# A change to a kernel

A Trainium2 kernel in raw Bass for eight cores. Each change is traced through the code before it is run; then its result is given, and at the end why.

## The inputs

From the reference program:

~~~python
kernel_name = 'mk_seq_postln_d1_jaxref_1024_e2a92d'
~~~

The reference program's inputs, by name, type and shape, before any split over the cores:

~~~text
L0_attn_x: float32 [1, 16384, 1024]
L0_attn_time_mix_k: float32 [1, 1, 1024]
L0_attn_time_mix_v: float32 [1, 1, 1024]
L0_attn_time_mix_r: float32 [1, 1, 1024]
L0_attn_time_decay: float32 [16, 64]
L0_attn_time_first: float32 [16, 64]
L0_attn_Wk: float32 [1024, 1024]
L0_attn_Wv: float32 [1024, 1024]
L0_attn_Wr: float32 [1024, 1024]
L0_attn_Wo: float32 [1024, 1024]
L0_attn_ln_g: float32 [1024]
L0_attn_ln_b: float32 [1024]
L0_ffn_gate_w: float32 [8, 1024]
L0_ffn_w_up: float32 [8, 2048, 1024]
L0_ffn_w_down: float32 [8, 1024, 2048]
L0_ffn_expert_bias: float32 [8]
~~~

## The kernel

This version passes the check below. Parts that the changes do not touch are left out, as marked.

~~~python
import contextlib
import numpy as np
import concourse.bass as bass
import concourse.mybir as mybir
from concourse.bass_utils import run_bass_kernel_spmd
F32 = mybir.dt.float32
BF16 = mybir.dt.bfloat16
I32 = mybir.dt.int32
U8 = mybir.dt.uint8
AF = mybir.ActivationFunctionType
ALU = mybir.AluOpType
AX = mybir.AxisListType
NCORES = 8
C = 1024
KC = 8
TC = 2048
WARM = 512
TT = 512
NT = 1 + TC // TT
NE = 8
HID = 2048
HC = HID // 128
LN_EPS = 1e-5
NEG = -1e30
NSUB = TC // 128
# ... lines 26 to 31 stand in the diff
ORDER = [0] + [u for i in range(1, SPLIT) for u in (i, SPLIT + i - 1)]
NLIST = len(ORDER)
assert sorted(ORDER) == list(range(NPAIR))
FIRST = [2 * _n for _n in range(NLIST + 1)]
SET = [int(u >= SPLIT) for u in ORDER]
TURN = [u - SPLIT * int(u >= SPLIT) for u in ORDER]
CST = {}
# ... lines 39 to 45 stand in the diff
CSTW = _n
class Signal:
    def __init__(self, sem, known):
        self.sem = sem
# ... lines 50 to 52 left out
    def up(self, *event, step=1):
        self.n += step
        self.found[event] = self.n
        return self.sem, step
    def at(self, *event):
# ... lines 58 to 73 stand in the diff
    xr_d = nc.dram_tensor("xr", [TC, C], F32, kind="ExternalInput").ap()
    wk_d = nc.dram_tensor("wk", [128, KC * C], F32, kind="ExternalInput").ap()
    wv_d = nc.dram_tensor("wv", [128, KC * C], F32, kind="ExternalInput").ap()
    wr_d = nc.dram_tensor("wr", [128, KC * C], F32, kind="ExternalInput").ap()
    wo_d = nc.dram_tensor("wo", [128, KC * C], F32, kind="ExternalInput").ap()
    wx_d = nc.dram_tensor("wx", [NE * 16 * 128, QE // 4], F32, kind="ExternalInput").ap()
# ... lines 80 to 86 stand in the diff
    with st:
        def sb(name, shape, dt):
            return st.enter_context(nc.sbuf_tensor(name, shape, dt))
        W8 = sb("W8", [128, NSLOT * QE * 2], U8)
        XTN = KC * (TT + 1)
        F8 = sb("F8", [128, 4 * XTN + 6 * 8192 + 4096], U8)
        CONST = sb("CONST", [128, CSTW], F32)
# ... lines 94 to 96 left out
        SMALL = sb("SMALL", [128, 96], F32)
        MASK1 = sb("MASK1", [128, NSUB * NE], BF16)
        MASK2 = sb("MASK2", [128, NSUB * NE], BF16)
        PRE = sb("PRE", [128, 32], BF16)
        CUM = sb("CUM", [128, NE], BF16)
# ... lines 102 to 109 stand in the diff
        WW2 = sb("WW2", [128, NSUB], F32)
        RT = sb("RT", [128, 320], F32)
        EX = sb("EX", [128, 112], F32)
        TOK = sb("TOK", [128, 128], F32)
# ... lines 114 to 120 stand in the diff
            return CONST[:, lo + a:(hi if b is None else lo + b)]
        TRI = CONSTB[:, 0:128]
        ONEB = CONSTB[:, 128:256]
        IDB = CONSTB[:, 256:384]
        IDF = c("ident")
        SL = 2 * QE
        SLOT = [W8[:, i * SL:(i + 1) * SL].bitcast(BF16) for i in range(NSLOT)]
        WKT, WVT, WRT, WOT = [w.rearrange("p (k m) -> p k m", k=KC) for w in SLOT[0:4]]
        O = W8[:, 4 * SL:4 * SL + 8192].bitcast(BF16).rearrange("p (k t) -> p k t", k=KC)
        OSQ = W8[:, 4 * SL + 8192:5 * SL].bitcast(BF16).rearrange("p (k t) -> p k t", k=KC)
        ACCG = W8[:, 4 * SL:4 * SL + 4096].bitcast(F32)
        ACCB = W8[:, 4 * SL + 4096:4 * SL + 8192].bitcast(F32)
        MEANW = W8[:, 4 * SL + 8192:4 * SL + 12288].bitcast(F32)
        ONES = W8[:, 4 * SL + 12288:4 * SL + 12800].bitcast(F32)
# ... lines 135 to 140 stand in the diff
        XT = F8[:, 0:4 * XTN].bitcast(F32).rearrange("p (k t) -> p k t", k=KC)
        MK, MV, MR = [[F8[:, 4 * XTN + (2 * i + b) * 8192:4 * XTN + (2 * i + b + 1) * 8192].bitcast(BF16)
# ... lines 143 to 154 stand in the diff
        U = [st.enter_context(nc.psum_tensor(f"U{i}", [128, 1024], F32)) for i in range(4)]
        P = [U[i // 2][:, (i % 2) * 512:(i % 2) * 512 + 512] for i in range(8)]
        PB = [p.bitcast(BF16) for p in P]
        sg = {s: Signal(st.enter_context(nc.semaphore(s)), known and known[s]) for s in SIGNALS}
# ... lines 159 to 165 stand in the diff
            return sg[name].up(*event)
        V, S, T_, G, SY = nc.vector, nc.scalar, nc.tensor, nc.gpsimd, nc.sync
        blk = st.enter_context(nc.Block())
        LAST = NT - 1
        @blk.tensor
        def _(eng):
            def wait(name, *event):
                eng.wait_ge(sg[name].sem, sg[name].at(*event))
            def project(bank, w, x, mc):
                for kc in range(KC):
                    ins = T_.matmul(P[bank], w[:, kc, mc * 128:(mc + 1) * 128], x[:, kc, :],
                                    start=(kc == 0), stop=(kc == KC - 1))
                return ins
            def gate_round(t, m, bank):
                j, half = divmod(m, 2)
                wait("a_x1", t, j)
                for i in range(4):
                    k = half * 4 + i
                    ins = T_.transpose(P[bank][:, i * 128:(i + 1) * 128],
                                       ZX[:, j, k * 128:(k + 1) * 128], IDF)
                ins.then_inc(*up("p_round", t, m))
            def logits(t, j):
                wait("a_gt", t, 2 * j + 1)
                if t > 1 and j == 0:
                    wait("a_score", t - 1)
                    wait("v_dst", t - 1, "d")
                for k in range(KC):
                    ins = T_.matmul(P[7][:, j * 8:(j + 1) * 8], GT[:, k, :],
                                    c("gate", k * 8, k * 8 + 8),
                                    start=(k == 0), stop=(k == KC - 1))
                ins.then_inc(*up("p_logit", t, j))
            def rank(t):
                wait("v_pre", t)
                wait("a_score", t)
# ... lines 200 to 211 stand in the diff
                        wait("a_k", t - 1, KC - 2 + mc)
                    if t > 1 and mc == 0:
                        wait("v_st", t - 1, "mean")
                    project(mc % 2, WKT, MK[b], mc).then_inc(*up("p_k", t, mc))
                    if mc == 0:
                        eng.wait_ge(sem["d_wv"], 16)
# ... lines 218 to 222 left out
                    if t > 1 and mc == 0:
                        wait("v_z", t - 1, 2)
# ... lines 225 to 227 left out
                            eng.wait_ge(sem["d_wr"], 16)
# ... lines 229 to 242 left out
            def stats(t):
# ... lines 244 to 246 left out
                    eng.wait_ge(sem["d_cstb"], 16)
                for j in range(4):
                    for i, src in enumerate((O, OSQ)):
                        for kc in range(KC):
                            ins = T_.matmul(P[0][:, 2 * j + i:2 * j + i + 1],
# ... lines 252 to 254 left out
            def out_proj(t):
                if t == 1:
                    wait("v_wo", KC - 1)
                for j in range(4):
                    if j >= 2:
                        wait("v_z", t, j - 2)
                    for n in range(2):
                        for kc in range(KC):
                            ins = T_.matmul(P[2 + 2 * (j % 2) + n], O[:, kc, j * 128:(j + 1) * 128],
                                            WOT[:, kc, n * 512:(n + 1) * 512],
                                            start=(kc == 0), stop=(kc == KC - 1))
                    ins.then_inc(*up("p_wo", t, j))
            attention(0)
            wait("v_acc", "b", KC - 1)
            wait("v_set", 0)
            for n in range(2):
                T_.matmul(P[4 + n], ONES, ACCG[:, n * 512:(n + 1) * 512], start=True, stop=True)
                ins = T_.matmul(P[6 + n], ONES, ACCB[:, n * 512:(n + 1) * 512],
                                start=True, stop=True)
            ins.then_inc(*up("p_setup"))
            wait("v_wo", KC - 1)
            wait("a_cvec")
            for t in range(1, NT):
                attention(t)
# ... lines 279 to 311 stand in the diff
                q = 4 * SET[n] + quarter
                eng.wait_ge(wsem[q], 64 * (TURN[n] + 1))
                return SLOT[q]
            def up_group(n):
                cols = 256
                wait("a_xt", FIRST[n + 1] - 1)
# ... lines 318 to 329 stand in the diff
                w = weights(n, 2 + half).rearrange("p (k m) -> p k m", k=HC)
                for b in range(2):
                    blk = FIRST[n] + b
# ... lines 333 to 339 stand in the diff
            for blk in range(2):
                rows_t(blk)
            for n in range(NLIST):
                up_group(n)
                for half in range(2):
                    if n + 1 < NLIST:
                        rows_t(FIRST[n + 1] + half)
                    if half == 0:
                        wait("v_h", n, HC - 1)
                    down_half(n, half)
        @blk.vector
        def _(eng):
            def wait(name, *event):
                eng.wait_ge(sg[name].sem, sg[name].at(*event))
# ... lines 354 to 400 left out
                eng.wait_ge(sem["d_wo"], 16)
# ... lines 402 to 429 left out
                V.tensor_tensor(MSQ, MEAN, MEAN, ALU.mult).then_inc(*up("v_st", t, "sq"))
                wait("v_st", t, "sq")
                V.tensor_tensor(VAR, VAR, MSQ, ALU.subtract).then_inc(*up("v_st", t, "var"))
# ... lines 433 to 445 left out
                V.tensor_scalar(mean, s_, 1.0 / C, None, ALU.mult).then_inc(*up("v_ln", t, j, "m"))
                wait("a_sq", t, j)
                wait("v_ln", t, j, "m")
                V.tensor_tensor(sq, mean, mean, ALU.mult).then_inc(*up("v_ln", t, j, "sq"))
# ... lines 450 to 452 left out
                V.tensor_tensor(var, var, sq, ALU.subtract).then_inc(*up("v_ln", t, j, "v"))
# ... lines 454 to 462 left out
            BI, EQ, PR, B2, DD, TM, TN = [RT[:, 32 * i:32 * i + 32] for i in range(1, 8)]
# ... lines 464 to 469 left out
                V.tensor_reduce(M1, by_e(src), AX.X, ALU.max).then_inc(*up("v_mask", t, n, "max"))
# ... lines 471 to 476 left out
                V.tensor_reduce(F1, by_e(PR), AX.X, ALU.max).then_inc(*up("v_mask", t, n, "first"))
# ... lines 478 to 481 left out
            def masks(t):
                q = (t - 1) * 32
                wait("a_score", t)
                V.tensor_tensor(BI, SC, c("eb"), ALU.add).then_inc(*up("v_mask", t, "b"))
                wait("v_mask", t, "b")
                top(t, BI, MASK1[:, q:q + 32], 1)
                V.scalar_tensor_tensor(B2, MASK1[:, q:q + 32], NEG, BI, ALU.mult, ALU.add
                                       ).then_inc(*up("v_mask", t, "b2"))
                wait("v_mask", t, "b2")
                top(t, B2, MASK2[:, q:q + 32], 2)
                if t > 1:
                    wait("p_rank", t - 1)
                V.tensor_tensor(BOTH[:, :], MASK1[:, q:q + 32], MASK2[:, q:q + 32], ALU.add
                                ).then_inc(*up("v_mask", t, "both"))
                V.tensor_copy(PRE[:, 0:8], CUM[:, :]).then_inc(*up("v_mask", t, "p0"))
                wait("v_mask", t, "p0")
                for j in range(1, 5):
                    dst = PRE[:, 8 * j:8 * j + 8] if j < 4 else CUM[:, :]
                    ins = V.tensor_tensor(dst, PRE[:, 8 * j - 8:8 * j], BOTH[:, 8 * j - 8:8 * j],
                                          ALU.add)
                    if j < 4:
                        ins.then_inc(*up("v_mask", t, "p", j))
                        wait("v_mask", t, "p", j)
                    else:
                        ins.then_inc(*up("v_pre", t))
                for i, (m, ww) in enumerate(((MASK1, WW1), (MASK2, WW2))):
                    V.tensor_tensor(TM, m[:, q:q + 32], SC, ALU.mult).then_inc(*up("v_mask", t, "w", i))
                    wait("v_mask", t, "w", i)
                    V.tensor_reduce(ww[:, 4 * t - 4:4 * t], by_e(TM), AX.X, ALU.add
                                    ).then_inc(*up("v_mask", t, "ww", i))
                    wait("v_mask", t, "ww", i)
            def places(t):
                q = (t - 1) * 32
                wait("p_rank", t)
# ... lines 516 to 531 stand in the diff
                mixes(0, kc, "kv")
            wait("a_dec")
            for mc in range(KC):
                chain(0, mc)
            setup()
            for t in range(1, NT):
                for mc in range(KC):
                    chain(t, mc)
# ... lines 540 to 545 stand in the diff
                zed(t, 2)
                norm1b(t, 0)
                norm1(t, 1)
                zed(t, 3)
                norm1b(t, 1)
                norm1(t, 2)
# ... lines 552 to 565 stand in the diff
            K8 = view(RT, 0, [8, 8], [1, 8])
            V.tensor_tensor(K8, view(EX, ROWS, [1, 8], [0, 8]),
                            view(CONST, CST["k256"][0], [0, 8], [1, 8]), ALU.is_gt
                            ).then_inc(*up("v_tab", "over"))
            wait("v_tab", "over")
            V.tensor_reduce(ex(PAIRS), K8, AX.X, ALU.add).then_inc(*up("v_tab", "pairs"))
            wait("v_tab", "pairs")
            V.tensor_tensor(K8, view(EX, PAIRS, [0, 8], [1, 8]),
                            view(CONST, CST["lt"][0], [8, 8], [1, 8]), ALU.mult
                            ).then_inc(*up("v_tab", "lt"))
            wait("v_tab", "lt")
            V.tensor_reduce(ex(BEFORE), K8, AX.X, ALU.add).then_inc(*up("v_tab", "before"))
            wait("v_tab", "before")
            V.tensor_tensor(view(RT, 64, [8, 2], [1, 8]), view(EX, PAIRS, [8, 2], [1, 8]),
                            view(CONST, CST["eq"][0], [0, 2], [1, 8]), ALU.mult
                            ).then_inc(*up("v_tab", "mine"))
            wait("v_tab", "mine")
            V.tensor_reduce(ex(SEL, 2), view(RT, 64, [8, 2], [1, 8]), AX.X, ALU.add
                            ).then_inc(*up("v_tab", "sel"))
            AT, LEFT, PLACE = [ex(SEL + 2 + i, 1) for i in range(3)]
            wait("v_tab", "sel")
            V.scalar_tensor_tensor(LEFT, ex(SEL, 1), -2.0, c("j"), ALU.mult, ALU.add
                                   ).then_inc(*up("v_tab", "left"))
            V.scalar_tensor_tensor(AT, ex(SEL + 1, 1), 2.0, c("j1"), ALU.mult, ALU.add
                                   ).then_inc(*up("v_tab", "at"))
            wait("v_tab", "at")
            V.scalar_tensor_tensor(PLACE, LEFT, 0.0, AT, ALU.is_lt, ALU.mult).then_inc(*up("v_tab", "place"))
# ... lines 593 to 619 stand in the diff
            def tables():
                V.scalar_tensor_tensor(ex(BASE), ex(BEFORE), 256.0, c("e2k"), ALU.mult, ALU.subtract
                                       ).then_inc(*up("v_fin", "base"))
                wait("v_fin", "base")
            def positions(a, m, d, pi):
                V.tensor_tensor(P8, view(m, 0, [8, NSUB], [1, 8]), view(EX, BASE, [0, NSUB], [1, 8]), ALU.mult
                                ).then_inc(*up("v_fin", a, "x"))
                wait("v_fin", a, "x")
                V.tensor_reduce(RT[:, 128:128 + NSUB], P8, AX.X, ALU.add).then_inc(*up("v_fin", a, "base"))
                wait("v_fin", a, "base")
                V.tensor_tensor(pi[:, :], RT[:, 128:128 + NSUB], d[:, :], ALU.add
                                ).then_inc(*up("v_fin", a, "pos"))
                wait("v_fin", a, "pos")
            def squares(n):
# ... lines 634 to 649 stand in the diff
                    rows_out(n, b)
                if n == 4:
                    tables()
                if n == 5:
                    positions("a", MASK1, D1, PI1)
                if n == 10:
                    positions("b", MASK2, D2, PI2)
                if n == 15:
                    for i, ww in enumerate((WW1, WW2)):
                        V.tensor_tensor(ww[:, :], ww[:, :], ww[:, :], ALU.mult
                                        ).then_inc(*up("v_fin", "w2", i))
            wait("v_fin", "w2", 1)
            eng.wait_ge(sem["d_x1in"], 16)
            def col(k, i):
                return LASTS[:, k * NSUB + i:k * NSUB + i + 1]
            def sum_a(i):
                eng.wait_ge(tsem[i], 32)
                V.scalar_tensor_tensor(OUT[:, i, :], YA[:, 2 * i, :], WW1[:, i:i + 1], X1L[:, i, :],
                                       ALU.mult, ALU.add).then_inc(*up("v_z1", i))
            def sum_b(i):
                wait("v_z1", i)
                V.scalar_tensor_tensor(OUT[:, i, :], YA[:, 2 * i + 1, :], WW2[:, i:i + 1], OUT[:, i, :],
                                       ALU.mult, ALU.add, accum_out=col(0, i)
                                       ).then_inc(*up("v_z2", i))
# ... lines 674 to 702 left out
        def _(eng):
            def wait(name, *event):
                eng.wait_ge(sg[name].sem, sg[name].at(*event))
# ... lines 706 to 719 left out
            def gate_copy(t, m, bank):
                half = m % 2
                wait("p_round", t, m)
                if m >= 2:
                    wait("p_logit", t, m // 2 - 1)
                elif t > 1:
                    wait("p_logit", t - 1, 3)
                S.activation(GT[:, 4 * half:4 * half + 4, :].rearrange("p k t -> p (k t)"), P[bank],
                             AF.Copy).then_inc(*up("a_gt", t, m))
# ... lines 729 to 738 left out
                    eng.wait_ge(sem["d_x1"], 16 * 4 * (t - 1))
# ... lines 740 to 750 left out
            eng.wait_ge(sem["d_cst"], 16)
# ... lines 752 to 756 left out
            for t in range(1, NT):
# ... lines 758 to 768 left out
                wait("v_st", t, "var")
                S.activation(STD, VAR, AF.Sqrt).then_inc(*up("a_root", t, "o"))
# ... lines 771 to 773 left out
                square(t, 2)
                normal(t, 1)
                square(t, 3)
# ... lines 777 to 792 stand in the diff
                wait("p_xt", blk)
# ... lines 794 to 800 stand in the diff
            for n in range(NLIST):
                for hb in range(HC):
                    relu(n, hb)
# ... lines 804 to 820 left out
        def _(eng):
            def wait(name, *event):
                eng.wait_ge(sg[name].sem, sg[name].at(*event))
            def delta(t, kc):
                if kc == 0:
                    eng.wait_ge(sem["d_x"], 16 * (t + 1))
# ... lines 827 to 832 left out
                G.tensor_tensor(D[kc % 2], XT[:, kc, 1:TT + 1], XT[:, kc, 0:TT], ALU.subtract
                                ).then_inc(*up("g_d", t, kc))
            def residual(t, j):
                eng.wait_ge(xrsem[j], 16 * t)
# ... lines 837 to 852 stand in the diff
                    m = ORDER.index(ORDER[n] - 1)
                    wait(*(("p_up", m, 7), ("p_up", m, 15), ("p_dn", m, 1, 0), ("p_dn", m, 1, 1))[quarter])
                for k in range(4):
                    col = 16 * ORDER[n] + 4 * quarter + k
                    G.indirect_dma_start(SLOT[q][:, k * 2048:(k + 1) * 2048], None, wx_d,
                                         bass.IndirectOffsetOnAxis(WIDX[:, col:col + 1], 0),
                                         bounds_check=LAST_ROW, oob_is_err=False
                                         ).then_inc(wsem[q], 16)
            def gather(n):
                for b in range(2):
                    blk = FIRST[n] + b
                    if blk >= RING:
                        wait("p_xt", blk - RING)
                    col = 2 * ORDER[n] + b
                    G.indirect_dma_start(XG[:, blk % RING, :], None, x1_d,
# ... lines 868 to 874 stand in the diff
            for kc in range(KC):
                delta(0, kc)
            G.dma_start(WRT, wr_d.rearrange("p (k m) -> p k m", k=KC)).then_inc(sem["d_wr"], 16)
            for kc in range(KC):
                delta(1, kc)
            for t in range(1, NT):
# ... lines 881 to 907 stand in the diff
                    load(n, quarter)
            wait("p_xt", NBLK - 1)
            wait("p_up", NLIST - 1, HC - 1)
# ... lines 911 to 918 stand in the diff
                                         bass.IndirectOffsetOnAxis(pi[:, i:i + 1], 0)
                                         ).then_inc(tsem[i], 16)
            for i in range(NSUB):
                eng.wait_ge(tsem[i], 32)
        @blk.sync
        def _(eng):
            def wait(name, *event):
                eng.wait_ge(sg[name].sem, sg[name].at(*event))
            def x_load(t):
                SY.dma_start(XT, xt_d[t].rearrange("p (k t) -> p k t", k=KC)).then_inc(sem["d_x"], 16)
# ... lines 929 to 937 stand in the diff
            wait("v_mixk", 1, KC - 1)
            wait("v_mixv", 1, KC - 1)
            wait("v_mixr", 1, KC - 1)
            x_load(2)
            for t in range(1, NT):
                for j in range(4):
                    if t == 1:
                        wait("v_wo", KC - 1)
                    else:
                        wait("p_round", t - 1, 2 * j + 1)
                    r = (t - 1) * TT + j * 128
                    SY.dma_start(ZX[:, j, :], xr_d[r:r + 128, :]).then_inc(xrsem[j], 16)
                if t + 2 < NT:
                    wait("v_mixr", t + 1, KC - 1)
                    x_load(t + 2)
                for j in range(4):
                    wait("a_x1b", t, j)
# ... lines 955 to 976 stand in the diff
    nc, again = build_once(counts)
    assert counts == again
    return nc
# ... lines 980 to 984 left out
def kernel(L0_attn_x, L0_attn_time_mix_k, L0_attn_time_mix_v, L0_attn_time_mix_r,
# ... lines 986 to 989 left out
    def put(name, value):
        lo, hi = CST[name]
        cst[:, lo:hi] = value
# ... lines 993 to 1001 left out
    put("b", vec(L0_attn_ln_b))
    gate = np.asarray(L0_ffn_gate_w, np.float32)
    put("gate", gate.T.reshape(KC, 128, NE).transpose(1, 0, 2).reshape(128, KC * NE))
    put("ident", np.eye(128, dtype=np.float32))
# ... lines 1006 to 1012 stand in the diff
    put("j", np.tile(np.arange(16), NE)[:, None])
    put("j1", 1 + np.tile(np.arange(16), NE)[:, None])
    put("iota1", 1 + np.arange(NBLK)[None, :])
    put("erow", np.repeat(16 * 128 * (1 + np.arange(NE)), 16)[:, None])
# ... lines 1017 to 1025 left out
    up = np.asarray(L0_ffn_w_up, np.float32).transpose(0, 2, 1)
# ... lines 1027 to 1037 left out
    for core in range(NCORES):
        lo = core * TC - (WARM + 1)
        hi = (core + 1) * TC
# ... lines 1041 to 1052 left out
~~~

## The check

Each version is built for the chip and then run in the instruction-level simulator with its race detector on. The run must end, and the outputs must be finite and agree with the reference within bounds. A version can fail by a data race, a semaphore race, a deadlock, NaN or inf, wrong values, a read of memory that it has not written, or a refusal by the build. The simulator fills memory that was never written with NaN and refuses most reads of bytes that still belong to an earlier tile.

## Change 1, to the kernel above

~~~diff
--- before.py
+++ after.py
@@ -26,6 +26,8 @@
 QE = 8192
 NSLOT = 8
 RING = 8
+NRE = 8
+NYB = 8
 NPAIR = 23
 SPLIT = 12
 NBLK = 2 * NPAIR
@@ -39,7 +41,7 @@
 _n = 0
 for _name, _w in (("tmk", 8), ("tmv", 8), ("tmr", 8), ("td", 8), ("tf", 8), ("g", 8), ("b", 8),
                   ("gate", 64), ("ident", 128), ("eb", 32), ("pri", 32), ("ebase", 32),
-                  ("token", 16), ("k256", 8), ("lt", 64), ("eq", 8), ("j", 1), ("j1", 1),
+                  ("p", 1), ("sub", 16), ("iota", 128), ("k256", 8), ("lt", 64), ("eq", 8), ("j", 1), ("j1", 1),
                   ("iota1", NBLK), ("erow", 128), ("wrow", 16), ("e2k", 8)):
     CST[_name] = (_n, _n + _w)
     _n += _w
@@ -58,16 +60,16 @@
         return self.known[event] if self.known is not None else 1
 def view(t, first, *dims, partitions=128):
     return bass.AP(t, first, [[t.shape[1], partitions], *[list(d) for d in dims]])
-SIGNALS = ("p_k", "p_v", "p_r", "p_stat", "p_wo", "p_round", "p_logit", "p_rank", "p_setup", "p_count",
+SIGNALS = ("p_k", "p_v", "p_r", "p_stat", "p_wo", "p_round", "p_logit", "p_rank", "p_setup", "p_count", "p_tok",
            "p_up", "p_dn", "p_xt",
            "a_dec", "a_k", "a_osq", "a_cvec", "a_sq", "a_root", "a_x1b", "a_x1", "a_gt", "a_score",
            "a_relu", "a_xt", "a_ss", "a_sd", "a_out",
            "v_tm", "v_mixk", "v_mixv", "v_mixr", "v_kv", "v_scan", "v_state", "v_wkv", "v_o", "v_acc",
-           "v_wo", "v_st", "v_z", "v_ln", "v_mask", "v_pre", "v_dst", "v_tab", "v_fin", "v_h", "v_yb",
+           "v_wo", "v_st", "v_z", "v_ln", "v_mask", "v_pre", "v_dst", "v_hot", "v_tok", "v_tab", "v_fin", "v_h", "v_yb",
            "v_z1", "v_z2", "v_nm", "v_set",
-           "g_d", "g_x", "g_one")
-LOADS = ("d_cst", "d_cstb", "d_pad", "d_tok", "d_wk", "d_wv", "d_wr", "d_wo", "d_x", "d_x1", "d_sc",
-         "d_xr0", "d_xr1", "d_xr2", "d_xr3", "d_x1in", "d_out", "d_y0", "d_y1", "d_y2")
+           "g_d", "g_x")
+LOADS = ("d_cst", "d_cstb", "d_pre", "d_wk", "d_wv", "d_wr", "d_wo", "d_x", "d_x1",
+         "d_xr0", "d_xr1", "d_xr2", "d_xr3", "d_x1in", "d_out", "d_y")
 def build_once(known):
     nc = bass.Bass("TRN2", target_bir_lowering=False)
     xt_d = nc.dram_tensor("xt", [NT, 128, KC * (TT + 1)], F32, kind="ExternalInput").ap()
@@ -80,7 +82,6 @@
     cst_d = nc.dram_tensor("cst", [128, CSTW], F32, kind="ExternalInput").ap()
     cstb_d = nc.dram_tensor("cstb", [128, 384], F32, kind="ExternalInput").ap()
     out_d = nc.dram_tensor("out", [TC, C], F32, kind="ExternalOutput").ap()
-    tok_d = nc.dram_tensor("tok", [NE * TC, 1], F32, kind="Internal").ap()
     x1_d = nc.dram_tensor("x1", [TC, C], BF16, kind="Internal").ap()
     y_d = nc.dram_tensor("y", [NBLK * 128, C], BF16, kind="Internal").ap()
     st = contextlib.ExitStack()
@@ -102,8 +103,9 @@
         BOTH = sb("BOTH", [128, 32], BF16)
         D1 = sb("D1", [128, NSUB], F32)
         D2 = sb("D2", [128, NSUB], F32)
-        DI1 = sb("DI1", [128, NSUB], I32)
-        DI2 = sb("DI2", [128, NSUB], I32)
+        HILO = sb("HILO", [128, 16], F32)
+        TOKS = sb("TOKS", [128, 256], F32)
+        HIGH = sb("HIGH", [128, 8 * 128], BF16)
         PI1 = sb("PI1", [128, NSUB], I32)
         PI2 = sb("PI2", [128, NSUB], I32)
         WW1 = sb("WW1", [128, NSUB], F32)
@@ -114,7 +116,7 @@
         ONEHOT = sb("ONEHOT", [128, NBLK], F32)
         IDX = sb("IDX", [128, NBLK], I32)
         WIDX = sb("WIDX", [128, 16 * NPAIR], I32)
-        GROUP = sb("GROUP", [128, 2 * NPAIR], F32)
+        GROUP = sb("GROUP", [128, 2 * NPAIR + 1], F32)
         LASTS = sb("LASTS", [128, 6 * NSUB], F32)
         def c(name, a=0, b=None):
             lo, hi = CST[name]
@@ -135,6 +137,7 @@
         ZX = W8[:, 5 * SL:6 * SL].bitcast(F32).rearrange("p (j c) -> p j c", j=4)
         X1B = W8[:, 6 * SL:6 * SL + 8192].bitcast(BF16).rearrange("p (n c) -> p n c", n=4)
         GT = W8[:, 6 * SL + 8192:6 * SL + 12288].bitcast(F32).rearrange("p (k t) -> p k t", k=KC)
+        LOW = W8[:, 6 * SL + 12288:7 * SL].bitcast(BF16).rearrange("p (n r) -> p n r", n=8)
         WOS = W8[:, 5 * SL:7 * SL].bitcast(F32).rearrange("p (k m) -> p k m", k=KC)
         KB, KV, A, D = [[W8[:, 7 * SL + 4096 * n + 2048 * i:7 * SL + 4096 * n + 2048 * (i + 1)].bitcast(F32)
                          for i in range(2)] for n in range(4)]
@@ -143,12 +146,13 @@
                        .rearrange("p (k t) -> p k t", k=KC) for b in range(2)] for i in range(3)]
         CV = F8[:, 4 * XTN + 49152:4 * XTN + 53248].bitcast(F32)
         XG = F8[:, 0:16384].bitcast(BF16).rearrange("p (n c) -> p n c", n=RING)
-        XTT = [F8[:, 16384 + 8192 * i:24576 + 8192 * i].bitcast(BF16).rearrange("p (k t) -> p k t", k=KC)
+        XTT = [F8[:, 16384 + 4096 * i:20480 + 4096 * i].bitcast(BF16).rearrange("p (k t) -> p k t", k=KC)
                for i in range(2)]
-        HT = F8[:, 32768:49152].bitcast(BF16).rearrange("p (k t) -> p k t", k=HC)
-        RE = [F8[:, 57344 + 1024 * i:58368 + 1024 * i].bitcast(BF16) for i in range(2)]
-        YB = [F8[:, 59392 + 2048 * i:61440 + 2048 * i].bitcast(BF16) for i in range(3)]
-        JUNK = HT.rearrange("p k t -> p (k t)")
+        HT = [F8[:, 24576 + 8192 * i:32768 + 8192 * i].bitcast(BF16).rearrange("p (k t) -> p k t", k=HC)
+              for i in range(2)]
+        RE = [F8[:, 40960 + 512 * i:41472 + 512 * i].bitcast(BF16) for i in range(NRE)]
+        YB = [F8[:, 45056 + 2048 * i:47104 + 2048 * i].bitcast(BF16) for i in range(NYB)]
+        JUNK = F8[:, 40960:45056].bitcast(BF16)
         YA = W8[:, 4 * SL:8 * SL].bitcast(BF16).rearrange("p (n c) -> p n c", n=2 * NSUB)
         X1L = F8[:, 0:32768].bitcast(BF16).rearrange("p (n c) -> p n c", n=NSUB)
         OUT = W8[:, 0:4 * SL].bitcast(F32).rearrange("p (n c) -> p n c", n=NSUB)
@@ -159,7 +163,7 @@
         sem = {s: st.enter_context(nc.semaphore(s)) for s in LOADS}
         wsem = [st.enter_context(nc.semaphore(f"w{i}")) for i in range(NSLOT)]
         gsem = [st.enter_context(nc.semaphore(f"rows{s}")) for s in range(RING)]
-        ysem = [sem["d_y0"], sem["d_y1"], sem["d_y2"]]
+        ysem = [st.enter_context(nc.semaphore(f"y{i}")) for i in range(NYB)]
         tsem = [st.enter_context(nc.semaphore(f"ya{i}")) for i in range(NSUB)]
         xrsem = [sem["d_xr0"], sem["d_xr1"], sem["d_xr2"], sem["d_xr3"]]
         def up(name, *event):
@@ -200,12 +204,20 @@
                 T_.matmul(P[7][:, 64:96], TRI, BOTH[:, :], start=True, stop=False)
                 T_.matmul(P[7][:, 64:96], ONEB, PRE[:, :], start=False, stop=True
                           ).then_inc(*up("p_rank", t))
+            def tokens(t):
+                wait("v_hot", t, "s")
+                for i in range(8):
+                    ins = T_.matmul(P[1][:, 0:256], HIGH[:, i * 128:(i + 1) * 128], LOW[:, i, :],
+                                    start=(i == 0), stop=(i == 7))
+                ins.then_inc(*up("p_tok", t))
             def attention(t):
                 b = t % 2
                 for mc in range(KC):
                     if mc == 0:
                         eng.wait_ge(sem["d_wk"], 16)
                         wait("v_mixk", t, KC - 1)
+                    if t > 3 and mc == 1:
+                        wait("v_tok", t - 3)
                     if mc >= 2:
                         wait("a_k", t, mc - 2)
                     elif t > 0:
@@ -279,33 +291,40 @@
                 if t > 1:
                     logits(t - 1, 3)
                 stats(t)
+                if t > 2:
+                    tokens(t - 2)
                 out_proj(t)
             rank(LAST - 1)
             for m in range(8):
-                bank = (0, 1, 6)[m % 3]
+                bank = (0, 2, 6)[m % 3]
                 if m >= 3:
                     wait("a_gt", LAST, m - 3)
+                elif bank == 2:
+                    wait("v_z", LAST, 2)
                 elif bank == 0:
                     wait("v_st", LAST, "mean")
                 gate_round(LAST, m, bank)
                 if m in (3, 5, 7):
                     logits(LAST, m // 2 - 1)
             logits(LAST, 3)
+            tokens(LAST - 1)
             rank(LAST)
             T_.matmul(P[6][:, 0:8], ONEB, CUM[:, :], start=True, stop=True
                       ).then_inc(*up("p_count", 0))
+            wait("v_tok", LAST - 1)
+            tokens(LAST)
             wait("v_tab", "hot")
             T_.matmul(P[6][:, 16:16 + NBLK], c("erow"), ONEHOT[:, :], start=True, stop=True
                       ).then_inc(*up("p_count", 1))
-            eng.wait_ge(sem["d_tok"], 16)
+            wait("v_tab", "tok")
             T_.matmul(P[0][:, 64:64 + NBLK], TOK[:, :], ONEHOT[:, :], start=True, stop=True
                       ).then_inc(*up("p_count", 2))
             def rows_t(blk):
                 eng.wait_ge(gsem[blk % RING], 16 * (blk // RING + 1))
-                if blk >= 2:
-                    wait("a_xt", blk - 2)
+                if blk >= 1:
+                    wait("a_xt", blk - 1)
                 for k in range(KC):
-                    ins = T_.transpose(PB[2 + blk % 2][:, k * 128:(k + 1) * 128],
+                    ins = T_.transpose(PB[3][:, k * 128:(k + 1) * 128],
                                        XG[:, blk % RING, k * 128:(k + 1) * 128], IDB)
                 ins.then_inc(*up("p_xt", blk))
             def weights(n, quarter):
@@ -318,12 +337,12 @@
                 for hb in range(HC):
                     if hb % 8 == 0:
                         w = weights(n, hb // 8).rearrange("p (k m) -> p k m", k=KC)
-                    if hb >= 2:
-                        wait("a_relu", n, hb - 2)
+                    if hb >= 3:
+                        wait("a_relu", n, hb - 3)
                     elif n > 0:
-                        wait("a_relu", n - 1, HC - 2 + hb)
+                        wait("a_relu", n - 1, HC - 3 + hb)
                     for k in range(KC):
-                        ins = T_.matmul(P[hb % 2][:, 0:cols], w[:, k, (hb % 8) * 128:(hb % 8 + 1) * 128],
+                        ins = T_.matmul(P[(HC * n + hb) % 3][:, 0:cols], w[:, k, (hb % 8) * 128:(hb % 8 + 1) * 128],
                                         XTT[n % 2][:, k, 0:cols], start=(k == 0), stop=(k == KC - 1))
                     ins.then_inc(*up("p_up", n, hb))
             def down_half(n, half):
@@ -333,7 +352,7 @@
                     if half == 0 and blk >= 2:
                         wait("v_yb", blk - 2)
                     for k in range(HC):
-                        ins = T_.matmul(P[4 + 2 * (blk % 2) + half], HT[:, k, b * 128:(b + 1) * 128],
+                        ins = T_.matmul(P[4 + 2 * (blk % 2) + half], HT[n % 2][:, k, b * 128:(b + 1) * 128],
                                         w[:, k, :], start=(k == 0), stop=(k == HC - 1))
                     ins.then_inc(*up("p_dn", n, b, half))
             wait("v_tab", "idx")
@@ -516,16 +535,48 @@
                 V.tensor_tensor(DD, U[3][:, 512 + 64:512 + 96], c("ebase"), ALU.add
                                 ).then_inc(*up("v_dst", t, "d"))
                 wait("v_dst", t, "d")
-                for i, (m, d, di, tmp) in enumerate(((MASK1, D1, DI1, TM), (MASK2, D2, DI2, TN))):
+                for i, (m, d, tmp) in enumerate(((MASK1, D1, TM), (MASK2, D2, TN))):
                     V.tensor_tensor(tmp, m[:, q:q + 32], DD, ALU.mult).then_inc(*up("v_dst", t, "m", i))
                     wait("v_dst", t, "m", i)
                     V.tensor_reduce(d[:, 4 * t - 4:4 * t], by_e(tmp), AX.X, ALU.add
                                     ).then_inc(*up("v_dst", t, "s", i))
+                for i, d in enumerate((D1, D2)):
                     wait("v_dst", t, "s", i)
-                    V.tensor_copy(di[:, 4 * t - 4:4 * t], d[:, 4 * t - 4:4 * t]
-                                  ).then_inc(*up("v_dst", t, "i", i))
+                    V.tensor_scalar(HILO[:, 4 * i:4 * i + 4], d[:, 4 * t - 4:4 * t], 128.0, None, ALU.mod
+                                    ).then_inc(*up("v_dst", t, "lo", i))
+                for i, d in enumerate((D1, D2)):
+                    wait("v_dst", t, "lo", i)
+                    V.tensor_tensor(HILO[:, 8 + 4 * i:12 + 4 * i], d[:, 4 * t - 4:4 * t],
+                                    HILO[:, 4 * i:4 * i + 4], ALU.subtract).then_inc(*up("v_dst", t, "hi", i))
+                iota = view(CONST, CST["iota"][0], [0, 8], [1, 128])
+                if t > 1:
+                    wait("p_tok", t - 1)
+                wait("v_dst", t, "lo", 1)
+                V.tensor_tensor(LOW[:, :, 128:256], iota, view(HILO, 0, [1, 8], [0, 128]), ALU.is_equal
+                                ).then_inc(*up("v_hot", t, "lo"))
+                wait("v_dst", t, "hi", 1)
+                V.scalar_tensor_tensor(view(HIGH, 0, [128, 8], [1, 128]), iota, 128.0,
+                                       view(HILO, 8, [1, 8], [0, 128]), ALU.mult, ALU.is_equal
+                                       ).then_inc(*up("v_hot", t, "hi"))
+                wait("v_hot", t, "lo")
+                V.tensor_scalar(LOW[:, :, 0:128], LOW[:, :, 128:256], c("p"), None, ALU.mult
+                                ).then_inc(*up("v_hot", t, "p"))
+                wait("v_hot", t, "p")
+                for i in range(2):
+                    V.tensor_tensor(LOW[:, 4 * i:4 * i + 4, 128:256], LOW[:, 4 * i:4 * i + 4, 128:256],
+                                    view(CONST, CST["sub"][0] + 4 * t - 4, [1, 4], [0, 128]), ALU.mult
+                                    ).then_inc(*up("v_hot", t, "s") if i else up("v_hot", t, "s0"))
+            def add_tokens(t):
+                wait("p_tok", t)
+                if t == 1:
+                    V.tensor_copy(TOKS[:, :], P[1][:, 0:256]).then_inc(*up("v_tok", t))
+                else:
+                    wait("v_tok", t - 1)
+                    V.tensor_tensor(TOKS[:, :], TOKS[:, :], P[1][:, 0:256], ALU.add
+                                    ).then_inc(*up("v_tok", t))
             V.memset(ONES, 1.0).then_inc(*up("v_set", 0))
             V.memset(CUM[:, :], 0.0).then_inc(*up("v_set", 1))
+            V.memset(GROUP[:, 0:1], 2048.0).then_inc(*up("v_set", 2))
             wait("v_set", 1)
             eng.wait_ge(sem["d_cst"], 16)
             for kc in range(KC):
@@ -540,6 +591,10 @@
                     if mc == 1 and t > 2:
                         places(t - 2)
                 norm0(t)
+                if t > 1:
+                    masks(t - 1)
+                if t > 2:
+                    add_tokens(t - 2)
                 zed(t, 0)
                 zed(t, 1)
                 norm1(t, 0)
@@ -552,14 +607,14 @@
                 norm1b(t, 2)
                 norm1(t, 3)
                 norm1b(t, 3)
-                if t > 1:
-                    masks(t - 1)
             places(LAST - 1)
             masks(LAST)
+            add_tokens(LAST - 1)
             wait("v_pre", LAST)
             ROWS, PAIRS, BEFORE, BASE, SEL = 0, 8, 16, 24, 32
             def ex(first, n=8):
                 return EX[:, first:first + n]
+            places(LAST)
             wait("p_count", 0)
             V.tensor_copy(ex(ROWS), P[6][:, 0:8]).then_inc(*up("v_tab", "n"))
             wait("v_tab", "n")
@@ -593,27 +648,27 @@
             wait("v_tab", "place")
             V.tensor_scalar(ONEHOT[:, :], c("iota1"), PLACE, None, ALU.is_equal
                             ).then_inc(*up("v_tab", "hot"))
-            places(LAST)
             wait("p_count", 1)
-            FROM, SKIP = GROUP[:, 0:NPAIR], GROUP[:, NPAIR:2 * NPAIR]
+            FROM, SKIP = GROUP[:, 1:NPAIR + 1], GROUP[:, NPAIR + 1:2 * NPAIR + 1]
             V.tensor_copy(FROM, view(U[3], 16, [2, NPAIR])).then_inc(*up("v_tab", "from"))
             wait("v_tab", "from")
             V.tensor_scalar(SKIP, FROM, 0.0, None, ALU.is_equal).then_inc(*up("v_tab", "empty"))
-            V.tensor_tensor(RT[:, 1:NPAIR], GROUP[:, 1:NPAIR], GROUP[:, 0:NPAIR - 1], ALU.is_equal
+            V.tensor_tensor(RT[:, 0:NPAIR], FROM, GROUP[:, 0:NPAIR], ALU.is_equal
                             ).then_inc(*up("v_tab", "again"))
             wait("v_tab", "again")
-            V.tensor_tensor(SKIP[:, 1:NPAIR], SKIP[:, 1:NPAIR], RT[:, 1:NPAIR], ALU.add
-                            ).then_inc(*up("v_tab", "skip"))
-            BOTH_FIRST = view(GROUP, 0, [SPLIT, 2])
-            V.tensor_scalar(BOTH_FIRST, BOTH_FIRST, 2048.0, None, ALU.max).then_inc(*up("v_tab", "first"))
+            V.tensor_tensor(SKIP, SKIP, RT[:, 0:NPAIR], ALU.add).then_inc(*up("v_tab", "skip"))
             wait("v_tab", "skip")
-            V.memset(view(GROUP, NPAIR, [SPLIT, 2]), 0.0).then_inc(*up("v_tab", "always"))
+            V.memset(SKIP[:, SPLIT:SPLIT + 1], 0.0).then_inc(*up("v_tab", "always"))
             wait("v_tab", "always")
             V.scalar_tensor_tensor(FROM, SKIP, 65536.0, FROM, ALU.mult, ALU.add).then_inc(*up("v_tab", "row"))
             wait("v_tab", "row")
-            V.tensor_tensor(view(WIDX, 0, [16, NPAIR], [1, 16]), view(GROUP, 0, [1, NPAIR], [0, 16]),
+            V.tensor_tensor(view(WIDX, 0, [16, NPAIR], [1, 16]), view(GROUP, 1, [1, NPAIR], [0, 16]),
                             view(CONST, CST["wrow"][0], [0, NPAIR], [1, 16]), ALU.add
                             ).then_inc(*up("v_tab", "widx"))
+            add_tokens(LAST)
+            wait("v_tok", LAST)
+            V.scalar_tensor_tensor(TOK[:, :], TOKS[:, 128:256], 128.0, TOKS[:, 0:128], ALU.mult, ALU.add
+                                   ).then_inc(*up("v_tab", "tok"))
             wait("p_count", 2)
             V.tensor_copy(IDX[:, :], P[0][:, 64:64 + NBLK]).then_inc(*up("v_tab", "idx"))
             P8 = view(RT, 0, [8, NSUB], [1, 8])
@@ -634,16 +689,16 @@
                 cols = 256
                 for hb in range(HC):
                     wait("a_relu", n, hb)
-                    if n > 0 and hb == 0:
-                        wait("p_dn", n - 1, 1, 1)
-                    V.tensor_tensor(HT[:, hb, 0:cols], RE[hb % 2][:, 0:cols], RE[hb % 2][:, 0:cols], ALU.mult
+                    if n > 1 and hb == 0:
+                        wait("p_dn", n - 2, 1, 1)
+                    V.tensor_tensor(HT[n % 2][:, hb, 0:cols], RE[hb % NRE], RE[hb % NRE], ALU.mult
                                     ).then_inc(*up("v_h", n, hb))
             def rows_out(n, b):
                 blk = FIRST[n] + b
                 wait("p_dn", n, b, 1)
-                if blk >= 3:
-                    eng.wait_ge(ysem[blk % 3], 16 * (blk // 3))
-                V.tensor_copy(YB[blk % 3], U[2 + blk % 2][:, :]).then_inc(*up("v_yb", blk))
+                if blk >= NYB:
+                    eng.wait_ge(ysem[blk % NYB], 16 * (blk // NYB))
+                V.tensor_copy(YB[blk % NYB], U[2 + blk % 2][:, :]).then_inc(*up("v_yb", blk))
             for n in range(NLIST):
                 squares(n)
                 for b in range(2):
@@ -777,16 +832,18 @@
                 normal(t, 2)
                 normal(t, 3)
             for m in range(8):
-                gate_copy(LAST, m, (0, 1, 6)[m % 3])
+                gate_copy(LAST, m, (0, 2, 6)[m % 3])
+                if m == 4:
+                    S.activation(SMALL[:, 80:81], SMALL[:, 32:33], AF.Sigmoid)
             score(LAST)
             def relu(n, hb):
                 cols = 256
                 wait("p_up", n, hb)
-                if hb >= 2:
-                    wait("v_h", n, hb - 2)
+                if hb >= NRE:
+                    wait("v_h", n, hb - NRE)
                 elif n > 0:
-                    wait("v_h", n - 1, HC - 2 + hb)
-                S.activation(RE[hb % 2][:, 0:cols], P[hb % 2][:, 0:cols], AF.Relu
+                    wait("v_h", n - 1, HC - NRE + hb)
+                S.activation(RE[hb % NRE], P[(HC * n + hb) % 3][:, 0:cols], AF.Relu
                              ).then_inc(*up("a_relu", n, hb))
             def rows_t(n, b):
                 blk = FIRST[n] + b
@@ -794,7 +851,7 @@
                 if n >= 2 and b == 0:
                     wait("p_up", n - 2, HC - 1)
                 S.activation(XTT[n % 2][:, :, b * 128:(b + 1) * 128],
-                             PB[2 + blk % 2].rearrange("p (k t) -> p k t", k=KC), AF.Copy
+                             PB[3].rearrange("p (k t) -> p k t", k=KC), AF.Copy
                              ).then_inc(*up("a_xt", blk))
             for b in range(2):
                 rows_t(0, b)
@@ -837,16 +894,10 @@
                 if t == 1 and j == 0:
                     wait("a_cvec")
                 G.tensor_tensor(ZX[:, j, :], ZX[:, j, :], CV, ALU.add).then_inc(*up("g_x", t, j))
-            def scatter(t):
-                if t == 1:
-                    eng.wait_ge(sem["d_pad"], 16)
-                for j in range(4):
-                    n = 4 * t - 4 + j
-                    for i, di in enumerate((DI1, DI2)):
-                        wait("v_dst", t, "i", i)
-                        G.indirect_dma_start(tok_d, bass.IndirectOffsetOnAxis(di[:, n:n + 1], 0),
-                                             c("token", n, n + 1), None
-                                             ).then_inc(sem["d_sc"], 16)
+            def preload(quarter):
+                G.dma_start(SLOT[quarter].rearrange("p (k c) -> p k c", k=4),
+                            wx_d[512 * quarter:512 * quarter + 512, :].rearrange("(k p) c -> p k c", p=128)
+                            ).then_inc(sem["d_pre"], 16)
             def load(n, quarter):
                 q = 4 * SET[n] + quarter
                 if TURN[n] > 0:
@@ -868,7 +919,6 @@
                                          bass.IndirectOffsetOnAxis(IDX[:, col:col + 1], 0)
                                          ).then_inc(gsem[blk % RING], 16)
             LAST_ROW = G.to_reg(NE * 16 * 128 - 1)
-            G.memset(TOK[:, :], 0.0).then_inc(*up("g_one"))
             G.dma_start(CONSTB[:, :], cstb_d).then_inc(sem["d_cstb"], 16)
             G.dma_start(WKT, wk_d.rearrange("p (k m) -> p k m", k=KC)).then_inc(sem["d_wk"], 16)
             G.dma_start(WVT, wv_d.rearrange("p (k m) -> p k m", k=KC)).then_inc(sem["d_wv"], 16)
@@ -881,27 +931,32 @@
                 for kc in range(KC):
                     if t + 1 < NT:
                         delta(t + 1, kc)
-                if t > 2:
-                    scatter(t - 2)
                 for j in range(4):
                     residual(t, j)
-            scatter(LAST - 1)
-            scatter(LAST)
+            wait("p_r", LAST, KC - 1)
+            for quarter in range(3):
+                preload(quarter)
+            wait("p_wo", LAST, 3)
+            preload(3)
+            eng.wait_ge(sem["d_pre"], 64)
             wait("v_tab", "widx")
-            wait("p_wo", LAST, 3)
             load(0, 0)
             wait("v_tab", "idx")
             eng.wait_ge(sem["d_x1"], 16 * 16)
             gather(0)
             load(0, 1)
+            gather(1)
             load(0, 2)
             load(0, 3)
-            gather(1)
-            for quarter in range(4):
-                load(2, quarter)
+            load(2, 0)
+            load(1, 0)
+            load(1, 1)
+            load(2, 1)
+            load(1, 2)
+            load(1, 3)
+            load(2, 2)
+            load(2, 3)
             gather(2)
-            for quarter in range(4):
-                load(1, quarter)
             for n in range(3, NLIST):
                 gather(n)
                 for quarter in range(4):
@@ -911,8 +966,8 @@
             G.dma_start(X1L, x1_d.rearrange("(n p) c -> p n c", p=128)).then_inc(sem["d_x1in"], 16)
             wait("p_dn", NLIST - 1, 1, 1)
             wait("v_fin", "b", "pos")
-            for i in range(3):
-                eng.wait_ge(ysem[i], 16 * len(range(i, NBLK, 3)))
+            for i in range(NYB):
+                eng.wait_ge(ysem[i], 16 * len(range(i, NBLK, NYB)))
             for i in range(NSUB):
                 for k, pi in enumerate((PI1, PI2)):
                     G.indirect_dma_start(YA[:, 2 * i + k, :], None, y_d,
@@ -929,9 +984,6 @@
             SY.dma_start(CONST[:, :], cst_d).then_inc(sem["d_cst"], 16)
             x_load(0)
             SY.dma_start(WOS, wo_d.rearrange("p (k m) -> p k m", k=KC)).then_inc(sem["d_wo"], 16)
-            wait("g_one")
-            SY.dma_start(tok_d.rearrange("(p n) o -> p (n o)", p=128), TOK[:, :]
-                         ).then_inc(sem["d_pad"], 16)
             wait("v_mixk", 0, KC - 1)
             wait("v_mixv", 0, KC - 1)
             x_load(1)
@@ -955,22 +1007,18 @@
                     r = (t - 1) * TT + j * 128
                     SY.dma_start(x1_d[r:r + 128, :], X1B[:, j, :]
                                  ).then_inc(sem["d_x1"], 16)
-            eng.wait_ge(sem["d_pad"], 16)
-            eng.wait_ge(sem["d_sc"], 16 * 32)
-            SY.dma_start(TOK[:, :], tok_d.rearrange("(p n) o -> p (n o)", p=128)
-                         ).then_inc(sem["d_tok"], 16)
             for n in range(NLIST):
                 for b in range(2):
                     blk, place = FIRST[n] + b, 2 * ORDER[n] + b
                     wait("v_yb", blk)
-                    SY.dma_start(y_d[place * 128:(place + 1) * 128, :], YB[blk % 3]
-                                 ).then_inc(ysem[blk % 3], 16)
+                    SY.dma_start(y_d[place * 128:(place + 1) * 128, :], YB[blk % NYB]
+                                 ).then_inc(ysem[blk % NYB], 16)
             for i in range(NSUB):
                 wait("a_out", i)
                 SY.dma_start(out_d[i * 128:(i + 1) * 128, :], OUT[:, i, :]).then_inc(sem["d_out"], 16)
             eng.wait_ge(sem["d_out"], 16 * NSUB)
-            for i in range(3):
-                eng.wait_ge(ysem[i], 16 * len(range(i, NBLK, 3)))
+            for i in range(NYB):
+                eng.wait_ge(ysem[i], 16 * len(range(i, NBLK, NYB)))
     return nc, {s: sg[s].found for s in SIGNALS}
 def build_nc():
     _, counts = build_once(None)
@@ -1006,7 +1054,9 @@
     put("eb", np.tile(np.asarray(L0_ffn_expert_bias, np.float32).reshape(1, NE), (1, 4)))
     put("pri", np.tile(NE - np.arange(NE), 4)[None, :])
     put("ebase", np.tile(TC * np.arange(NE), 4)[None, :])
-    put("token", 128 * np.arange(NSUB)[None, :] + np.arange(128)[:, None])
+    put("p", np.arange(128)[:, None])
+    put("sub", np.arange(NSUB)[None, :])
+    put("iota", np.arange(128)[None, :])
     put("k256", 256 * np.arange(8)[None, :])
     put("lt", np.tril(np.ones((NE, NE)), -1).reshape(1, -1))
     put("eq", np.repeat(np.eye(NE), 16, axis=0))
~~~

### Trace

1. The hunks, in order.
   - Constants: `NRE = 8`, `NYB = 8`. The `token` column is replaced by `p`, `sub`, `iota`.
   - Signals `p_tok`, `v_hot`, `v_tok` arrive; `g_one`, `d_pad`, `d_sc`, `d_tok` go. DRAM `tok_d` goes; `HILO`, `TOKS`, `HIGH` arrive; `GROUP` gains a column.
   - Layout: `LOW` in W8 slot 6. In F8, `XTT` shrinks, `HT` is doubled and moved to 24576, `RE` moves to 40960 (8 buffers), `YB` to 45056 (8 buffers), `JUNK` to 40960.
   - TensorE: `tokens(t)` into bank 1; last gate rounds on banks 0, 2, 6; `rows_t` on bank 3 only; up projections rotate over banks 0 to 2.
   - VectorE: one-hots in `places`, `add_tokens`, `masks` moved earlier, new skip logic, two-deep `squares`.
   - ScalarE: a dummy Sigmoid and new indices. GpSimd: `scatter` removed, `preload` added, loads reordered. Sync: the pad and token DMAs are removed.

2. Token arithmetic. `HILO[0:8]` holds d mod 128 for D1 then D2, and `HILO[8:16]` holds d minus that. `HIGH[p,i,r]` is 1 where 128·r equals the high part; `LOW[p,i,128+c]` is 1 where c equals the low part. The left half is scaled by p ≤ 127, the right by sub ≤ 15, all exact in bf16. `TOK = 128 * TOKS[:,128:256] + TOKS[:,0:128]` gives 128·sub + p at [d // 128, d % 128], the same layout as the removed `"(p n) o -> p (n o)"` load. Values agree.

3. Bank 1 sharing. Could the k projection overwrite a token sum? `tokens(1)` is issued at t=3 and read by `add_tokens(1)`; attention(4) waits `v_tok` 1 before mc=1. `tokens(2)` at t=4 is read by `add_tokens(2)`, and `tokens(3)` waits `v_hot` 3, raised by `places(3)`, later on the same strictly FIFO VectorE queue. `tokens(4)` waits `v_tok` 3. Up projections come after `v_tab idx`. Each reuse has a reader before it.

4. Deadlock at the tail. TensorE: tokens(3), rank(4), count 0, `v_tok` 3, tokens(4), `hot`, count 1, `tok`, count 2. VectorE: places(3), masks(4), add_tokens(3), places(4), count 0, ..., hot, count 1, ..., widx, add_tokens(4), tok, count 2, idx. Each wait names something already reachable. In the loop, `masks(t-1)` needs `a_score`; logits(t-1,3) precedes stats(t) on TensorE. The ScalarE line placing `score(t-1)` is left out, so that point is not settled here.

5. Gate banks at the end. m=1 takes bank 2 after `wait("v_z", LAST, 2)`, the reader of banks 2 and 3 for j=2. Bank 3 is then free for `rows_t` too. m=7 also takes bank 2, and `logits(LAST, 3)` waits `a_gt` 7. These hold.

6. Skip logic. Does dropping the max with 2048 expose an empty place 12? There are 4096 assignments in pairs of 256, so at least 16 places are non-empty, and places 0 and 12 always are. Place 0 compares with `GROUP[:,0] = 2048`, expert 0, which `preload` brought to slots 0 to 3 from rows 512·quarter + 128·k + p; `d_pre` ≥ 64 is awaited before `load(0, 0)`. Slots 0 to 2 are overwritten after `p_r` LAST 7, slot 3 after `p_wo` LAST 3.

7. Load order. ORDER starts 0, 1, 12. `load(1, 2)` waits `p_dn(0,1,0)`, and TensorE first meets `rows_t(2)`, whose `gather(1)` is issued already. `rows_t(4)` comes only in n=1, after `p_dn(0,1,1)`, which frees GpSimd to issue `gather(2)`. No cycle.

8. F8 in bytes: XG 0–16384, XTT 16384–24576, HT[0] 24576–32768, HT[1] 32768–40960, RE 40960–45056, YB 45056–61440. All fit in 69664 and are disjoint. `relu` waits `v_h` eight back, `squares` waits `p_dn` two groups back, and YB waits `ysem` eight back.

9. What else aliases F8? `X1L = F8[:, 0:32768]` is unchanged. Formerly HT was 32768–49152, above it. Now X1L's rows n = 12 to 15 are exactly HT[0]. Who uses HT[0] last? NLIST is 1 + 2·11 = 23, so the last group is n=22, and 22 % 2 = 0: the final group uses HT[0].

10. What orders the X1L load? GpSimd runs `wait("p_xt", NBLK - 1)`, `wait("p_up", NLIST - 1, HC - 1)`, then at once `G.dma_start(X1L, ...)`; `wait("p_dn", NLIST - 1, 1, 1)` stands after it. `p_up(22, 15)` shows only that TensorE finished the last up projection. It frees XTT and XG, but `squares(22)` must still write at least `HT[0][:, 15]`, because it needs `a_relu(22, 15)`, which needs that same `p_up`. After that `down_half(22, 0)` and `(22, 1)` read all of HT[0].

11. Does another edge close it? The DMA waits on no `v_h` or `p_dn` of group 22. The `p_dn` waits inside `load(22, ...)` concern group `ORDER.index(ORDER[22] - 1)`: ORDER[22] is 22 and place 21 is n=20. VectorE waits `d_x1in` only after its whole loop. So the DMA write to 24576–32768 is unordered against VectorE's writes and TensorE's reads there. By the Trainium skill's overview, engines run in parallel and synchronise only through semaphores.

12. Remaining places. JUNK over RE is used in the closing stage. Whether SMALL column 32 is written before the dummy Sigmoid rests on unprinted lines. The `GROUP[:,0:1]` memset is followed by a long VectorE chain with self-waits.

13. Ranking. The unordered overlap of X1L with HT[0] in the last group exists on every schedule; nothing earlier in the printed lines fails. If the detector did not speak, values in the last pair would be corrupted. The forecast is a data race at the X1L load.

Verdict before the run: it fails with a data race (chance of passing: 4 in 100).

### Result

The version was refused by the build.

~~~text
AssertionError: ran out of SBUF while allocating tensor WIDX (dt.int32[128, 368]); need 1472B, have 968B (base=228376, top=229344)
  line 1031, in _get_nc: _NC_CACHE["nc"] = build_nc()
  line 1024, in build_nc: _, counts = build_once(None)
  line 118, in build_once: WIDX = sb("WIDX", [128, 16 * NPAIR], I32)
  line 90, in sb: return st.enter_context(nc.sbuf_tensor(name, shape, dt))
~~~

## Trying a fix

The allocator stops at WIDX, int32[128, 368], which needs 1472 B per partition where 968 B remain. GROUP (188 B) and LASTS (384 B) follow, so, ignoring padding, 1076 B are missing. The change added 64 B of HILO, 1024 B of TOKS, 2048 B of HIGH, 516 B of CONST and 4 B of GROUP, and freed 128 B of DI1 and DI2. The line for HIGH is the largest. A repair must supply about 1076 B, and padding, without a live overlap. HIGH is last read by tokens(LAST), and WIDX is first written afterwards, so one 2048 B tensor can carry both, with a wait on p_tok before the rewrite. W8 and F8 have no printed gap during attention. The same failure to fit lifetimes stands in steps 9 to 11: X1L loads over HT[0], so its load moves behind the last p_dn.

~~~diff
--- before.py
+++ after.py
@@ -106,5 +106,4 @@
         HILO = sb("HILO", [128, 16], F32)
         TOKS = sb("TOKS", [128, 256], F32)
-        HIGH = sb("HIGH", [128, 8 * 128], BF16)
         PI1 = sb("PI1", [128, NSUB], I32)
         PI2 = sb("PI2", [128, NSUB], I32)
@@ -116,5 +115,6 @@
         ONEHOT = sb("ONEHOT", [128, NBLK], F32)
         IDX = sb("IDX", [128, NBLK], I32)
-        WIDX = sb("WIDX", [128, 16 * NPAIR], I32)
+        WIDX = sb("WIDX", [128, 512], I32)
+        HIGH = WIDX[:, :].bitcast(BF16)
         GROUP = sb("GROUP", [128, 2 * NPAIR + 1], F32)
         LASTS = sb("LASTS", [128, 6 * NSUB], F32)
@@ -556,5 +556,5 @@
                                 ).then_inc(*up("v_hot", t, "lo"))
                 wait("v_dst", t, "hi", 1)
-                V.scalar_tensor_tensor(view(HIGH, 0, [128, 8], [1, 128]), iota, 128.0,
+                V.scalar_tensor_tensor(HIGH.rearrange("p (n r) -> p n r", n=8), iota, 128.0,
                                        view(HILO, 8, [1, 8], [0, 128]), ALU.mult, ALU.is_equal
                                        ).then_inc(*up("v_hot", t, "hi"))
@@ -663,4 +663,5 @@
             V.scalar_tensor_tensor(FROM, SKIP, 65536.0, FROM, ALU.mult, ALU.add).then_inc(*up("v_tab", "row"))
             wait("v_tab", "row")
+            wait("p_tok", LAST)
             V.tensor_tensor(view(WIDX, 0, [16, NPAIR], [1, 16]), view(GROUP, 1, [1, NPAIR], [0, 16]),
                             view(CONST, CST["wrow"][0], [0, NPAIR], [1, 16]), ALU.add
@@ -964,6 +965,6 @@
             wait("p_xt", NBLK - 1)
             wait("p_up", NLIST - 1, HC - 1)
+            wait("p_dn", NLIST - 1, 1, 1)
             G.dma_start(X1L, x1_d.rearrange("(n p) c -> p n c", p=128)).then_inc(sem["d_x1in"], 16)
-            wait("p_dn", NLIST - 1, 1, 1)
             wait("v_fin", "b", "pos")
             for i in range(NYB):
~~~

Sharing saves 1472 B against 1076 B missing, so, ignoring padding, 396 B stay free after LASTS. TensorE issues tokens(LAST) before count 1, so the new p_tok wait adds no cycle. The last p_dn follows every write and read of HT[0], and VectorE wants d_x1in only after its loop. The risks are the rest of a change that has never run: the place of score(t-1), the uses of JUNK and SMALL column 32 in left-out lines, and the build's acceptance of the mod operation. Chance of passing: 66 in 100.

The patched version was refused by the build.

~~~text
DOES NOT COMPILE: (TensorScalarPtr: I-8150)Source Kernel "build_once:"File "kernel.py",line 545 [INTERNAL_ERROR] [NCC_IXCG864] ISA check failed
 6# 0x0000563A7652559B in bin/walrus_driver
[cut]
~~~

### A second try, on top of the first

The first fault is gone: allocation now passes, and the build reaches code generation, where a fault shows that the first one hid. The message names TensorScalarPtr at line 545 with "ISA check failed"; the rest is cut. In the hunk that starts at 535, and with the first patch shifting no line there, 545 is V.tensor_scalar on HILO with 128.0 and ALU.mod. Printed tensor_scalar lines use mult, max and is_equal, so the operation mod, set by the change, is likely what is refused. This repair supplies the exact high and low parts by adds and a subtract. Places are integers below 16384. After subtracting 63.5 the value lies within 63.5 of its multiple of 128; adding 1610612736, where fp32 steps by 128, rounds to that multiple, and removing it leaves the high part. No other mod is printed.

~~~diff
--- before.py
+++ after.py
@@ -543,10 +543,15 @@
                 for i, d in enumerate((D1, D2)):
                     wait("v_dst", t, "s", i)
-                    V.tensor_scalar(HILO[:, 4 * i:4 * i + 4], d[:, 4 * t - 4:4 * t], 128.0, None, ALU.mod
-                                    ).then_inc(*up("v_dst", t, "lo", i))
+                    V.tensor_scalar(HILO[:, 8 + 4 * i:12 + 4 * i], d[:, 4 * t - 4:4 * t], -63.5, None, ALU.add
+                                    ).then_inc(*up("v_dst", t, "mid", i))
+                for name, shift in (("round", 1610612736.0), ("hi", -1610612736.0)):
+                    for i in range(2):
+                        wait("v_dst", t, "mid" if name == "round" else "round", i)
+                        V.tensor_scalar(HILO[:, 8 + 4 * i:12 + 4 * i], HILO[:, 8 + 4 * i:12 + 4 * i],
+                                        shift, None, ALU.add).then_inc(*up("v_dst", t, name, i))
                 for i, d in enumerate((D1, D2)):
-                    wait("v_dst", t, "lo", i)
-                    V.tensor_tensor(HILO[:, 8 + 4 * i:12 + 4 * i], d[:, 4 * t - 4:4 * t],
-                                    HILO[:, 4 * i:4 * i + 4], ALU.subtract).then_inc(*up("v_dst", t, "hi", i))
+                    wait("v_dst", t, "hi", i)
+                    V.tensor_tensor(HILO[:, 4 * i:4 * i + 4], d[:, 4 * t - 4:4 * t],
+                                    HILO[:, 8 + 4 * i:12 + 4 * i], ALU.subtract).then_inc(*up("v_dst", t, "lo", i))
                 iota = view(CONST, CST["iota"][0], [0, 8], [1, 128])
                 if t > 1:
~~~

Each step is an fp32 add stored as fp32 in HILO, with a wait before it is read; the rounding never meets a tie, since the distance is at most 63.5. The waits on "lo" and "hi" before LOW and HIGH still name raised events. The new risk is a further refusal behind this one, for instance the wide one-hot instructions, or a race in left-out lines that no run has yet reached. Chance of passing: 68 in 100.

The patched version passed the check.

The run confirms both refusals are cured: only the `HILO` arithmetic changed, so `mod` on that line was the refused part. The patched version was not run on a chip. The `X1L` move was never tested alone; it gives up the load's overlap with the last down projections. The added `p_tok` wait follows a `p_count` wait that TensorE raises later.

## Why change 1 failed

Every `sb` call claims its own bytes in each partition for the whole kernel, whether or not the lifetimes meet. The allocator's limit decides; the Trainium skill's SBUF page gives 224 KiB active per partition, about 208 KiB of it usable after descriptor scratch. Before the change, ignoring padding, 2452 bytes were spare, which protected these lines; the change adds a net 3528.

The second fault had its own rule: an instruction must pass the build's ISA check, whatever its arithmetic would give. The runs bear out that `V.tensor_scalar` with `ALU.mod`, as written here, does not. The earlier kernel copied places to integers in `DI1` and `DI2` and had no printed `mod`.

By the code, `X1L` needs an edge after the last use of `HT[0]`. Formerly `HT` began at 32768, just past `X1L`.

On a chip. The build refuses this version, so no program exists and nothing reaches a chip.

The trace in hindsight. Step 8 is where the miss lies: "All fit in 69664 and are disjoint" adds up views inside `F8` only. No step added the new `sb` calls, although step 1 lists `HILO`, `TOKS` and `HIGH`. Step 13's "nothing earlier in the printed lines fails" is false: two refusals by the build come first, so the forecast of a data race named the wrong kind of failure.

The printed shapes suffice for the first: `W8` 131072, `F8` 69664, `CONST` 3076, the other printed tensors before `WIDX` 7168, then `WIDX` 1472, `GROUP` 188 and `LASTS` 384 make 213024. That already passes about 208 KiB, before `CONSTB`.

For the second, step 2 took "d mod 128" as arithmetic and did not ask whether the instruction is legal; its arithmetic argument was sound.

The race of steps 9 to 11 was never run by itself, since no unmended version got past the build. By the code it is a real fault. In the patched version the `X1L` load comes after the last `p_dn`, which closes it.

To carry over. When a change adds SBUF tensors or widens a constant table in a kernel that nearly fills its partitions, add up every printed allocation against the usable bytes before tracing order; checking aliases inside one buffer does not replace that sum. Then question each operation that the kernel did not use before: correct arithmetic does not make it an instruction that the build accepts.
